# A change to a kernel

A Trainium2 kernel in Tile for eight cores. Each change is traced through the code before it is run; then its result is given, and at the end why.

## The inputs

From the reference program:

~~~python
kernel_name = 'mk_adaln_d1_jaxref_r4_a2eb44'
~~~

The reference program's inputs, by name, type and shape, before any split over the cores:

~~~text
L0_attn_x: bfloat16 [8, 1024, 256]
L0_attn_wq: bfloat16 [256, 256]
L0_attn_aq: bfloat16 [16, 256]
L0_attn_bq: bfloat16 [256, 16]
L0_attn_wk: bfloat16 [256, 256]
L0_attn_ak: bfloat16 [16, 256]
L0_attn_bk: bfloat16 [256, 16]
L0_attn_wv: bfloat16 [256, 256]
L0_attn_av: bfloat16 [16, 256]
L0_attn_bv: bfloat16 [256, 16]
L0_attn_wo: bfloat16 [256, 256]
L0_attn_ao: bfloat16 [16, 256]
L0_attn_bo: bfloat16 [256, 16]
L0_ffn_Wg: bfloat16 [4, 256]
L0_ffn_bg: bfloat16 [4]
L0_ffn_Wi: bfloat16 [1024, 256]
L0_ffn_Wo: bfloat16 [256, 1024]
L0_ffn_A: bfloat16 [4, 4, 256]
L0_ffn_B: bfloat16 [4, 1024, 4]
L0_c: bfloat16 [8, 256]
L0_wmod: bfloat16 [256, 1536]
~~~

## The kernel

This version passes the check below. Parts that the changes do not touch are left out, as marked.

~~~python
import concourse.bass as bass
from concourse import mybir
BF = mybir.dt.bfloat16
F32 = mybir.dt.float32
ALU = mybir.AluOpType
AF = mybir.ActivationFunctionType
AX = mybir.AxisListType
PSUM = bass.MemoryType.PSUM
CW = 256
ORDER = (1, 2, 0, 3)
FIN = [(2, 3), (4, 5), (0, 1), (6,), (7,)]
SHIFT = 24.0
HIGH = 100.0
LOW = 46.0
LAG = 2
# ... lines 16 to 18 left out
def kernel(tc, ins, outs):
# ... lines 20 to 23 left out
    def pool(*a, **k):
        p = tc.tile_pool(*a, **k)
        ctxs.append(p)
        return p.__enter__()
    cst = pool(name="cst", bufs=1)
    big = pool(name="big", bufs=1)
    wk_ = pool(name="work", bufs=2)
    pp = pool(name="pp", bufs=20)
    ps_c = pool(name="ps_c", bufs=1, space=PSUM)
    ps_a = pool(name="ps_a", bufs=7, space=PSUM)
    pe_cols = [0]
    def width(o):
        n = 1
# ... lines 37 to 42 stand in the diff
    def tr(o, i, idn):
        pe_cols[0] += width(o)
        return nc.tensor.transpose(o, i, idn)
    xs = big.tile([128, 8, 256], BF, name="xs")
    def ldx(a, b):
        nc.sync.dma_start(out=xs[:, a:b, :], in_=x[:, a * 128:b * 128].rearrange("o (t p) d -> p (o t) d", p=128))
    c2 = cst.tile([2, 128], BF, name="c2")
# ... lines 50 to 52 left out
    Aall = cst.tile([128, 256], BF, name="Aall")
    Ball = cst.tile([128, 2, 4, 32], BF, name="Ball")
    warm = cst.tile([1, 8], F32, name="warm")
# ... lines 56 to 66 stand in the diff
        i = "qkvo".index(n)
        eng.dma_start(out=Aall[32 * i:32 * i + 16, :], in_=ins["L0_attn_a" + n][:, :])
    def ldb(n, eng):
        i = "qkvo".index(n)
        eng.dma_start(out=Ball[:, :, i, 0:16], in_=ins["L0_attn_b" + n].rearrange("(t p) r -> p t r", p=128))
    def ldw(n):
        nc.sync.dma_start(out=wraw[n][:], in_=ins["L0_attn_w" + n].rearrange("(t p) d -> p t d", p=128))
    ldx(2, 4)
# ... lines 75 to 81 stand in the diff
    ldw("q")
    lda("q", nc.sync)
# ... lines 84 to 102 left out
    bgb = cst.tile([128, 4], BF, name="bgb")
    nc.sync.dma_start(out=bgb[:], in_=ins["L0_ffn_bg"][:].partition_broadcast(128))
    pj = cst.tile([128, 4], F32, name="pj")
    pmask = cst.tile([128, 2], F32, name="pmask")
    nc.gpsimd.memset(pj[:], 1.0)
    nc.gpsimd.affine_select(out=pj[:], in_=pj[:], pattern=[[-32, 4]], compare_op=ALU.is_ge, fill=0.0, base=0,
# ... lines 109 to 126 stand in the diff
                            channel_multiplier=1)
    nc.gpsimd.affine_select(out=bo[:], in_=bo[:], pattern=[[-128, 2], [16, 16]], compare_op=ALU.is_ge, fill=0.0, base=15,
# ... lines 129 to 131 left out
    nc.gpsimd.affine_select(out=neg[:], in_=neg[:], pattern=[[1, 128]], compare_op=ALU.is_ge, fill=0.0, base=-1,
# ... lines 133 to 135 left out
    nc.gpsimd.affine_select(out=negT[:], in_=negT[:], pattern=[[-1, 128]], compare_op=ALU.is_ge, fill=0.0, base=-1,
                            channel_multiplier=1)
# ... lines 138 to 164 stand in the diff
        for jj in range(2):
            for dt in range(2):
                for k in range(2):
                    for hl in range(2):
# ... lines 169 to 176 stand in the diff
    def ln_stats(src, ts):
        n = len(ts)
# ... lines 179 to 195 stand in the diff
        if act:
            pst = [ps_a.tile([128, 256], BF, name="lnps", tag="a") for _ in range(2)]
        else:
            ps = ps_a.tile([128, 2, 256], BF, name="lnps", tag="a")
            pst = [ps[:, dt] for dt in range(2)]
        for dt in range(2):
            for i in range(n):
                tr(pst[dt][:, i * 128:(i + 1) * 128], xn[:, i, dt * 128:(dt + 1) * 128], ident[:])
        for dt in range(2):
# ... lines 205 to 213 stand in the diff
        bt_ps = ps_a.tile([128, 256], BF, name="bt_ps", tag="a")
# ... lines 215 to 221 stand in the diff
        for dt in range(2):
            for ot in range(2):
                mm(ps[:, dt, ot * 128:(ot + 1) * 128], lhsT=wraw[n][:, ot, dt * 128:(dt + 1) * 128],
                                 rhs=ident[:], start=(dt + ot == 0), stop=False)
        for dt in range(2):
            mm(ps[:, dt, :], lhsT=Aall[32 * i:32 * i + 16, dt * 128:(dt + 1) * 128],
                             rhs=Bt[32 * i:32 * i + 16, :], start=False, stop=(dt == 1))
        WT[n] = big.tile([128, 2, 256], BF, name="WT" + n)
        return ps
    kX01 = [big.tile([128, 2, 512], BF, name=f"kX01{i}") for i in range(2)]
    kXc = {c: [big.tile([128, 2, 256], BF, name=f"kX{c}{i}") for i in range(2)] for c in (2, 3)}
    qXc = [[big.tile([128, 2, 256], BF, name=f"qX{c}{i}") for i in range(2)] for c in range(4)]
    def kx(par, kb):
        if kb < 4:
            return kX01[par][:, :, kb * 128:(kb + 1) * 128]
        return kXc[kb // 2][par][:, :, (kb % 2) * 128:(kb % 2 + 1) * 128]
    def qx(par, t):
        return qXc[t // 2][par][:, :, (t % 2) * 128:(t % 2 + 1) * 128]
    def proj_mm(p, n, mt, cols):
        for k in range(2):
            mm(p, lhsT=WT[n][:, k, mt * 128:(mt + 1) * 128], rhs=hT[:, k, cols], start=(k == 0), stop=(k == 1))
    def proj_v(c, act=False):
        p = ps_a.tile([128, 2, 256], F32, name="vp", tag="a")
        for mt in range(2):
            for k in range(2):
                mm(p[:, mt, :], lhsT=hT[:, k, c * CW + mt * 128:c * CW + (mt + 1) * 128],
# ... lines 248 to 256 stand in the diff
    def proj_f(n, c):
        p = ps_a.tile([128, 2, 256], F32, name=n + "p", tag="a")
# ... lines 259 to 265 stand in the diff
        for kb in [t] + list(range(t)):
            for jp in (0, 2):
                ps = [ps_a.tile([128, 4, 128], F32, name="Sn", tag="a") for _ in range(2)]
                if kb == t:
                    for p in ps:
                        mm(p[:], lhsT=ident[:], rhs=neg[:].unsqueeze(1).to_broadcast([128, 4, 128]), start=True, stop=False,
                           skip_group_check=True)
                for mt in range(2):
                    for par in range(2):
                        for j in (jp, jp + 1):
                            r = slice(32 * j, 32 * j + 32)
                            nc.tensor.matmul(ps[j - jp][:, 2 * mt + par, :], lhsT=qx(par, t)[r, mt, :],
# ... lines 278 to 288 stand in the diff
        set_rows(t, ps_a.tile([128, 2, 2, 128], BF, name="mnT", tag="a"))
        yield
# ... lines 291 to 304 stand in the diff
        for j in range(4):
            r = slice(32 * j, 32 * j + 32)
            for i in range(4):
                mt, par = divmod(i, 2)
                for b, k0 in enumerate(range(0, n, 512)):
                    ps, k1 = banks[b], min(n, k0 + 512)
                    for s0, tl in ((0, kX01), (512, kXc[2]), (768, kXc[3])):
                        a, e = max(k0, s0), min(k1, s0 + tl[0].shape[2])
                        if a < e:
                            nc.tensor.matmul(ps[:, a - k0:e - k0], lhsT=qx(par, t)[r, mt, :], rhs=tl[par][r, mt, a - s0:e - s0],
                                             start=True, stop=(e < n), skip_group_check=True)
                    if k1 == n:
# ... lines 317 to 327 stand in the diff
    kbs = cst.tile([16, 1], F32, name="kbs")
# ... lines 329 to 342 stand in the diff
        banks.append(ps_a.tile([128, 2, 2, 128], BF, name="mnT", tag="a"))
        with tc.If(rv > 0):
            for t in (2 * c, 2 * c + 1):
                exact_fallback(t, banks)
    def g_proj(c):
        ts = (2 * c, 2 * c + 1)
        mv, rs = ln_stats(xs, ts)
        yield
        yield
        xn = ln_norm(xs, ts, mv, rs)
        yield
        ln_tr(xn, ts, hT, 0)
# ... lines 355 to 368 stand in the diff
        ps = ps_a.tile([16, 2, 256], F32, name="nps", tag="a")
        for i, f in enumerate((sk, sq)):
# ... lines 371 to 378 stand in the diff
        flag_mm(c, vi)
        yield
        yield
    quads = []
    for c in ORDER:
        for t in (2 * c, 2 * c + 1):
            order = [t] + list(range(t))
            for n, kb in enumerate(order):
                quads.append((t, kb, n == 0, n == len(order) - 1))
    Sx, Px, cns, cxs = {}, {}, {}, [None]
    def q_scores(u):
        t, kb, first, last = quads[u]
        Sx[u] = [ps_a.tile([128, 2, 2, 128], F32, name="S", tag="a") for _ in range(4)]
        for jp in (0, 2):
            for mt in range(2):
                for par in range(2):
                    for j in (jp, jp + 1):
                        r = slice(32 * j, 32 * j + 32)
                        nc.tensor.matmul(Sx[u][j][:, mt, par, :], lhsT=kx(par, kb)[r, mt, :],
                                         rhs=qx(par, t)[r, mt, :], start=(kb != t or mt + par == 0), stop=(kb != t),
                                         skip_group_check=True)
        if kb == t:
            for j in range(4):
                mm(Sx[u][j][:].rearrange("p m r q -> p (m r) q"), lhsT=ident[:],
                   rhs=negT[:].unsqueeze(1).to_broadcast([128, 4, 128]), start=False, stop=True, skip_group_check=True)
    def q_exp(u):
        t, kb, first, last = quads[u]
        S = Sx.pop(u)
        Px[u] = []
# ... lines 408 to 414 stand in the diff
        if first:
            cxs[0] = ps_c.tile([128, 512], F32, name="cx")
        cx = cxs[0][:, 0:272].rearrange("p (j m r e) -> p j m r e", j=4, m=2, r=2)
        for j in range(4):
            for m in range(2):
                for par in range(2):
                    i = 2 * m + par
                    nc.tensor.matmul(cx[:, j, m, par, :], lhsT=Ps[j][:, i, :], rhs=Vc[kb // 2][:, kb % 2, 8 * m + 2 * j + par, :],
# ... lines 423 to 436 stand in the diff
    GAT = cst.tile([128, 2, 20], BF, name="GAT")
    BT = [big.tile([128, 8, 128], BF, name=f"BT{i}") for i in range(2)]
    flock = []
    half = [0]
    done = set()
# ... lines 442 to 448 stand in the diff
        for i, j in enumerate((2, 5)):
            gp = ps_a.tile([128, 256], F32, name="gp", tag="a")
            for k in range(2):
# ... lines 452 to 490 stand in the diff
            for j in range(4):
# ... lines 492 to 504 stand in the diff
    obs = [big.tile([128, len(f), 256], BF, name=f"ob{i}") for i, f in enumerate(FIN)]
    def dummy(n, w=512):
        d = ps_a.tile([128, 512], F32, name="warmup", tag="a")
        for _ in range(n):
            mm(d[:, 0:w], lhsT=ones[:, 0:128], rhs=ones[:, 0:w], start=True, stop=True)
    def g_finish(fi):
        ts = FIN[fi]
        n = len(ts)
        W = 128 * n
        tsl = slice(ts[0], ts[-1] + 1)
        hs = slice(ts[0] * 128, (ts[-1] + 1) * 128)
        tail = fi == len(FIN) - 1
# ... lines 517 to 519 left out
        while "out" not in done:
            yield
        cT = wk_.tile([128, 2, 256], BF, name="cT")
        ps2 = ps_a.tile([128, 2, 2, 128], BF, name="cps2", tag="a")
# ... lines 524 to 530 stand in the diff
        op = ps_a.tile([128, 2, 256], F32, name="op", tag="a")
        for i in range(n):
# ... lines 533 to 539 stand in the diff
        mv, rs = ln_stats(x2, ts)
        yield
        if not tail:
            yield
        xn = ln_norm(x2, ts, mv, rs)
        yield
        ln_tr(xn, ts, h2T, 4, act=tail)
        yield
        while "ffn" not in done:
            yield
        rp = ps_a.tile([128, 2, 20], F32, name="rp", tag="a")
# ... lines 551 to 560 left out
        def f_lora(ps, b, s):
            for f in range(nf):
                mm(ps[:, f, :], lhsT=BT[s][:, nf * b + f, :], rhs=lT[:, 0:W], start=False,
                                 stop=(f == nf - 1), skip_group_check=(s == 1))
        if tail:
            St = [ps_a.tile([128, nf, W], F32, name="Sf", tag="a") for _ in range(2)]
            for b in range(2):
                f_base(St[b], b)
            dummy(4)
# ... lines 570 to 623 stand in the diff
            yield
            while flock:
                yield
            flock.append(fi)
            for b in range(8 // nf):
                while half[0]:
                    yield
                ps = ps_a.tile([128, nf, W], F32, name="fps", tag="a")
# ... lines 632 to 642 stand in the diff
            for i in range(n):
                for jh in range(2):
                    for j in range(4 * jh, 4 * jh + 4):
                        mm(po[:, i, :], lhsT=rr[0][:, j, i * 128:(i + 1) * 128], rhs=WoT[:, j, :],
# ... lines 647 to 653 stand in the diff
                for b in range(2):
# ... lines 655 to 663 stand in the diff
                    po = ps_a.tile([128, 256], F32, name="po", tag="a")
                    pos.append(po)
                    for j in range(8):
# ... lines 667 to 680 stand in the diff
            mk_silu()
            mk_bt(0, 64)
            xn0 = ln_norm(xs, t0, *st0)
# ... lines 684 to 693 stand in the diff
            for ts, xn in ((t0, xn0), (t1, xn1)):
# ... lines 695 to 702 stand in the diff
                for i in range(2):
                    mm(hs_ps[:, dt:dt + 1], lhsT=xn1[:, i, dt * 128:(dt + 1) * 128], rhs=ones[:, 0:1], start=(i == 0), stop=(i == 1))
            dummy(2)
            kp = [ps_a.tile([128, 512], F32, name="kp", tag="a") for _ in range(2)]
            for mt in range(2):
                proj_mm(kp[mt][:], "k", mt, slice(0, 512))
            qp = [ps_a.tile([128, 256], F32, name="qp", tag="a") for _ in range(2)]
            for mt in range(2):
                proj_mm(qp[mt][:], "q", mt, slice(256, 512))
# ... lines 712 to 730 stand in the diff
            npq = ps_a.tile([16, 257], F32, name="npq", tag="a")
            for mt in range(2):
                mm(npq[:, 0:256], lhsT=bo[:, mt, :], rhs=sq0[:, mt, :], start=(mt == 0), stop=(mt == 1))
# ... lines 734 to 758 stand in the diff
            q_exp(0)
            proj_v(1)
# ... lines 761 to 767 left out
            q_scores(2)
            for i in range(2):
# ... lines 770 to 817 stand in the diff
                nc.sync.dma_start(out=out[:, t * 128:(t + 1) * 128, :].rearrange("r p d -> p r d"),
                                  in_=every[i][:, :, k * 256:(k + 1) * 256])
    for p in reversed(ctxs):
        p.__exit__(None, None, None)
~~~

## The check

Each version is built for the chip and then run in the instruction-level simulator with its race detector on. The run must end, and the outputs must be finite and agree with the reference within bounds. A version can fail by a data race, a semaphore race, a deadlock, NaN or inf, wrong values, a read of memory that it has not written, or a refusal by the build. The simulator fills memory that was never written with NaN and refuses most reads of bytes that still belong to an earlier tile. Tile gives a tile its slot at its first write; tiles of one tag take their slots in the order in which the code first writes them, while other ready work may be reordered; a deadlock over slots is found when the kernel is built. The race detector takes semaphore waits and drains, with what follows from them, as order. Queue order serves between TensorE's matmuls and transposes, except in the row-tile case below; on another engine it does not order a compute instruction's write after an earlier compute instruction's read, whatever the distance. It also counts as data races, when nothing orders them, two engines on one PSUM bank and 32-partition quadrant, reads included; two matmuls from different row tiles of one tiling mode into one bank and quadrant; and two Pool instructions in which different Q7 cores both read or both write the same 16 partitions, the cores being counted from each operand's start partition. A wait on an engine's compute instruction covers its earlier compute instructions. Most reads of SBUF or PSUM bytes last written under another tensor's name are refused, padding included.

## Change 1, to the kernel above

~~~diff
--- before.py
+++ after.py
@@ -37,6 +37,24 @@
         for d in o.shape[1:]:
             n *= d
         return n
+    now = [0.0]
+    free = {}
+    step_end = [0.0]
+    RATE = {"dve": (0.08, 1.05e-3), "pool": (0.15, 2.5e-3), "act": (0.06, 0.85e-3)}
+    class Eng:
+        def __init__(self, eng, key):
+            self.eng, self.key = eng, key
+        def __getattr__(self, name):
+            f = getattr(self.eng, name)
+            def call(*a, **k):
+                o = a[0] if a else k["out"]
+                n = width(a[1]) if name in ("tensor_reduce", "bn_stats") else width(o)
+                b, r = RATE[self.key]
+                free[self.key] = max(free.get(self.key, 0.0), now[0]) + b + r * n
+                step_end[0] = max(step_end[0], free[self.key])
+                return f(*a, **k)
+            return call
+    VE, GE, AE = Eng(nc.vector, "dve"), Eng(nc.gpsimd, "pool"), Eng(nc.scalar, "act")
     def mm(o, **k):
         pe_cols[0] += width(o)
         return nc.tensor.matmul(o, **k)
@@ -56,11 +74,11 @@
     ones = cst.tile([128, 512], BF, name="ones")
     ident = cst.tile([128, 128], BF, name="ident")
     zer = cst.tile([128, 240], BF, name="zer")
-    nc.vector.memset(zer[:], 0.0)
-    nc.vector.memset(Ball[:], 0.0)
-    nc.vector.memset(warm[:], 0.0)
-    nc.vector.memset(ones[:], 1.0)
-    nc.vector.memset(Aall[:], 0.0)
+    VE.memset(zer[:], 0.0)
+    VE.memset(Ball[:], 0.0)
+    VE.memset(warm[:], 0.0)
+    VE.memset(ones[:], 1.0)
+    VE.memset(Aall[:], 0.0)
     nc.gpsimd.affine_select(out=ident[:], in_=ones[:, 0:128], compare_op=ALU.is_equal, fill=0.0, base=0,
                             pattern=[[-1, 128]], channel_multiplier=1)
     def lda(n, eng):
@@ -75,7 +93,7 @@
     nc.sync.dma_start(out=c2[:], in_=ins["L0_c"].rearrange("o (k p) -> (o k) p", k=2))
     ldb("q", nc.scalar)
     ldb("k", nc.scalar)
-    nc.scalar.activation(warm[:], warm[:], AF.Exp)
+    AE.activation(warm[:], warm[:], AF.Exp)
     ldb("v", nc.scalar)
     ldb("o", nc.scalar)
     nc.sync.dma_start(out=wmod[:, :, 0:512], in_=wsrc[:, :, 0:512])
@@ -109,18 +127,18 @@
                             channel_multiplier=1)
     nc.gpsimd.affine_select(out=pj[:], in_=pj[:], pattern=[[32, 4]], compare_op=ALU.is_ge, fill=0.0, base=15,
                             channel_multiplier=-1)
-    nc.vector.tensor_reduce(pmask[:, 0:1], pj[:], AX.X, ALU.add)
-    nc.vector.tensor_scalar(pmask[:, 1:2], pmask[:, 0:1], -1.0, 1.0, ALU.mult, ALU.add)
+    VE.tensor_reduce(pmask[:, 0:1], pj[:], AX.X, ALU.add)
+    VE.tensor_scalar(pmask[:, 1:2], pmask[:, 0:1], -1.0, 1.0, ALU.mult, ALU.add)
     inj = cst.tile([128, 2], F32, name="inj")
     ij = cst.tile([128, 2, 4], F32, name="ij")
     nc.gpsimd.memset(ij[:], 1.0)
     nc.gpsimd.affine_select(out=ij[:], in_=ij[:], pattern=[[16, 2], [-32, 4]], compare_op=ALU.is_equal, fill=0.0, base=-16,
                             channel_multiplier=1)
-    nc.vector.tensor_reduce(inj[:], ij[:], AX.X, ALU.add)
+    VE.tensor_reduce(inj[:], ij[:], AX.X, ALU.add)
     injq = cst.tile([128, 2], F32, name="injq")
-    nc.vector.tensor_scalar(injq[:], inj[:], -4.0 * SHIFT, None, ALU.mult)
+    VE.tensor_scalar(injq[:], inj[:], -4.0 * SHIFT, None, ALU.mult)
     notinj = cst.tile([128, 2], F32, name="notinj")
-    nc.vector.tensor_scalar(notinj[:], inj[:], -1.0, 1.0, ALU.mult, ALU.add)
+    VE.tensor_scalar(notinj[:], inj[:], -1.0, 1.0, ALU.mult, ALU.add)
     bo = cst.tile([128, 2, 16], BF, name="bo")
     nc.gpsimd.memset(bo[:], 1.0)
     nc.gpsimd.affine_select(out=bo[:], in_=bo[:], pattern=[[128, 2], [-16, 16]], compare_op=ALU.is_ge, fill=0.0, base=0,
@@ -138,27 +156,27 @@
     mn = cst.tile([128, 2, 2, 128], BF, name="mn")
     nc.gpsimd.memset(mn[:], 0.0)
     thr = cst.tile([128, 4, 4], F32, name="thr")
-    nc.vector.memset(thr[:], 1.2e-38)
+    VE.memset(thr[:], 1.2e-38)
     for e in range(1, 4):
-        nc.vector.memset(thr[:, e, 0:e], 0.0)
+        VE.memset(thr[:, e, 0:e], 0.0)
     mhalf = cst.tile([128, 2], F32, name="mhalf")
-    nc.vector.memset(mhalf[:], -0.5)
+    VE.memset(mhalf[:], -0.5)
     Vc = [big.tile([128, 2, 16, 17], BF, name=f"V{c}") for c in range(4)]
     lo_t = [cst.tile([128, len(f), 128], BF, name=f"lo{i}") for i, f in enumerate(FIN)]
     Bp2 = [cst.tile([128, 8, 128], BF, name=f"Bp2{i}") for i in range(2)]
     sT = cst.tile([128, 2, 2], BF, name="sT")
     def mk_silu():
         th = cst.tile([2, 128], F32, name="th")
-        nc.scalar.activation(th[:], c2[:], AF.Tanh, scale=0.5)
+        AE.activation(th[:], c2[:], AF.Tanh, scale=0.5)
         sl = cst.tile([2, 128], F32, name="sl")
-        nc.vector.scalar_tensor_tensor(sl[:], th[:], 1.0, c2[:], ALU.add, ALU.mult)
+        VE.scalar_tensor_tensor(sl[:], th[:], 1.0, c2[:], ALU.add, ALU.mult)
         sl2 = cst.tile([2, 2, 128], BF, name="sl2")
-        nc.vector.tensor_scalar(sl2[:, 0, :], sl[:], 0.5, None, ALU.mult)
-        nc.vector.scalar_tensor_tensor(sl2[:, 1, :], sl[:], 0.5, sl2[:, 0, :], ALU.mult, ALU.subtract)
+        VE.tensor_scalar(sl2[:, 0, :], sl[:], 0.5, None, ALU.mult)
+        VE.scalar_tensor_tensor(sl2[:, 1, :], sl[:], 0.5, sl2[:, 0, :], ALU.mult, ALU.subtract)
         sT_ps = ps_a.tile([128, 4], BF, name="sT_ps", tag="a")
         for hl in range(2):
             tr(sT_ps[:, 2 * hl:2 * hl + 2], sl2[:, hl, :], ident[0:2, 0:2])
-        nc.vector.tensor_copy(sT[:], sT_ps[:].rearrange("p (a b) -> p a b", a=2))
+        VE.tensor_copy(sT[:], sT_ps[:].rearrange("p (a b) -> p a b", a=2))
     modc = cst.tile([128, 8], F32, name="modc")
     def mod_cols(first, col0):
         ps = ps_a.tile([128, 4], F32, name="modps", tag="a")
@@ -169,8 +187,8 @@
                         mm(ps[:, 2 * jj + dt:2 * jj + dt + 1],
                                          lhsT=wmod[:, k, (first + jj) * 256 + dt * 128:(first + jj) * 256 + dt * 128 + 128],
                                          rhs=sT[:, hl, k:k + 1], start=(k + hl == 0), stop=(k + hl == 2))
-        nc.vector.tensor_copy(modc[:, col0:col0 + 2], ps[:, 0:2])
-        nc.vector.tensor_scalar(modc[:, col0 + 2:col0 + 4], ps[:, 2:4], 1.0, None, ALU.add)
+        VE.tensor_copy(modc[:, col0:col0 + 2], ps[:, 0:2])
+        VE.tensor_scalar(modc[:, col0 + 2:col0 + 4], ps[:, 2:4], 1.0, None, ALU.add)
     hT = big.tile([128, 2, 1024], BF, name="hT")
     h2T = big.tile([128, 2, 1024], BF, name="h2T")
     x2 = big.tile([128, 8, 256], F32, name="x2")
@@ -179,17 +197,17 @@
         mv = wk_.tile([128, 2, 2], F32, name="mv", bufs=4)
         for i, t in enumerate(ts):
             st = wk_.tile([128, 6], F32, name="st", bufs=4)
-            nc.vector.bn_stats(st[:], src[:, t, :])
-            nc.vector.bn_aggr(mv[:, i, :], st[:])
+            VE.bn_stats(st[:], src[:, t, :])
+            VE.bn_aggr(mv[:, i, :], st[:])
         ve = wk_.tile([128, 2], F32, name="ve", bufs=4)
-        nc.gpsimd.tensor_scalar(ve[:, 0:n], mv[:, 0:n, 1], 1.0, 1e-5, ALU.mult, ALU.add)
+        GE.tensor_scalar(ve[:, 0:n], mv[:, 0:n, 1], 1.0, 1e-5, ALU.mult, ALU.add)
         rs = wk_.tile([128, 2], F32, name="rs", bufs=4)
-        nc.gpsimd.tensor_tensor(rs[:, 0:n], ve[:, 0:n], mhalf[:, 0:n], ALU.pow)
+        GE.tensor_tensor(rs[:, 0:n], ve[:, 0:n], mhalf[:, 0:n], ALU.pow)
         return mv, rs
     def ln_norm(src, ts, mv, rs):
         xn = wk_.tile([128, 2, 256], BF, name="xn", bufs=4)
         for i, t in enumerate(ts):
-            nc.vector.tensor_scalar(xn[:, i, :], src[:, t, :], mv[:, i, 0:1], rs[:, i:i + 1], ALU.subtract, ALU.mult)
+            VE.tensor_scalar(xn[:, i, :], src[:, t, :], mv[:, i, 0:1], rs[:, i:i + 1], ALU.subtract, ALU.mult)
         return xn
     def ln_tr(xn, ts, dst, mcol, act=False):
         n = len(ts)
@@ -205,9 +223,9 @@
             sc, bi = modc[:, mcol + 2 + dt:mcol + 3 + dt], modc[:, mcol + dt:mcol + dt + 1]
             o = dst[:, dt, ts[0] * 128:(ts[-1] + 1) * 128]
             if act and dt == 1:
-                nc.scalar.activation(o, pst[dt][:, 0:128 * n], AF.Identity, scale=sc, bias=bi)
+                AE.activation(o, pst[dt][:, 0:128 * n], AF.Identity, scale=sc, bias=bi)
             else:
-                nc.vector.tensor_scalar(o, pst[dt][:, 0:128 * n], sc, bi, ALU.mult, ALU.add)
+                VE.tensor_scalar(o, pst[dt][:, 0:128 * n], sc, bi, ALU.mult, ALU.add)
     Bt = cst.tile([128, 256], BF, name="Bt")
     WT = {}
     def mk_bt(lo, hi):
@@ -215,7 +233,7 @@
         for ot in range(2):
             tr(bt_ps[lo:hi, ot * 128:(ot + 1) * 128],
                                 Ball[:, ot, lo // 32:hi // 32].rearrange("p a b -> p (a b)"), ident[:])
-        nc.scalar.mul(Bt[lo:hi], bt_ps[lo:hi], 1.0 / 16.0)
+        AE.mul(Bt[lo:hi], bt_ps[lo:hi], 1.0 / 16.0)
     def mkw(n):
         i = "qkvo".index(n)
         ps = ps_a.tile([128, 2, 256], F32, name="wps", tag="a")
@@ -248,9 +266,9 @@
                    rhs=WT["v"][:, k, :], start=(k == 0), stop=(k == 1))
         o, i = Vc[c][:, :, :, 0:16], p[:].rearrange("p t (h d) -> p t h d", d=16)
         if act:
-            nc.scalar.copy(o, i)
+            AE.copy(o, i)
         else:
-            nc.vector.tensor_copy(o, i)
+            VE.tensor_copy(o, i)
     def split(dst, src, ic, eng):
         for par in range(2):
             eng.tensor_scalar(dst[par][:], src[:], pmask[:, par:par + 1], ic[:, par:par + 1], ALU.mult, ALU.add)
@@ -259,7 +277,7 @@
         for mt in range(2):
             proj_mm(p[:, mt, :], n, mt, slice(c * CW, (c + 1) * CW))
         f = wk_.tile([128, 2, 256], BF, name=n + "f")
-        nc.vector.tensor_copy(f[:], p[:])
+        VE.tensor_copy(f[:], p[:])
         return f
     def g_exact(t):
         mx = wk_.tile([128, 4, 4], F32, name="mx")
@@ -278,11 +296,11 @@
                                              rhs=kx(par, kb)[r, mt, :], start=(kb != t), stop=True, skip_group_check=True)
                 for j in (jp, jp + 1):
                     if kb == t:
-                        nc.vector.tensor_reduce(mx[:, j, :], ps[j - jp][:], AX.X, ALU.max)
+                        VE.tensor_reduce(mx[:, j, :], ps[j - jp][:], AX.X, ALU.max)
                     else:
                         m2 = wk_.tile([128, 4], F32, name="m2")
-                        nc.vector.tensor_reduce(m2[:], ps[j - jp][:], AX.X, ALU.max)
-                        nc.vector.tensor_tensor(mx[:, j, :], mx[:, j, :], m2[:], ALU.max)
+                        VE.tensor_reduce(m2[:], ps[j - jp][:], AX.X, ALU.max)
+                        VE.tensor_tensor(mx[:, j, :], mx[:, j, :], m2[:], ALU.max)
                 yield
         set_nat(mx)
         yield
@@ -291,14 +309,14 @@
     def set_nat(mx):
         for par in range(2):
             o = mn[:, par].rearrange("p m (j r) -> p m j r", r=32)[:, :, :, 16 * (1 - par)]
-            nc.vector.tensor_scalar(o, mx[:].rearrange("p j (m r) -> p m j r", r=2)[:, :, :, par], 4.0 * SHIFT, -1.0,
+            VE.tensor_scalar(o, mx[:].rearrange("p j (m r) -> p m j r", r=2)[:, :, :, par], 4.0 * SHIFT, -1.0,
                                     ALU.add, ALU.mult)
     def set_rows(t, ps):
         for par in range(2):
             for mt in range(2):
                 tr(ps[:, par, mt, :], mn[:, par, mt, :], ident[:])
         for par in range(2):
-            nc.vector.scalar_tensor_tensor(qx(par, t), qx(par, t), notinj[:, par:par + 1], ps[:, par], ALU.mult, ALU.add)
+            VE.scalar_tensor_tensor(qx(par, t), qx(par, t), notinj[:, par:par + 1], ps[:, par], ALU.mult, ALU.add)
     def exact_fallback(t, banks):
         mx = wk_.tile([128, 4, 4], F32, name="mx")
         n = (t + 1) * 128
@@ -317,11 +335,11 @@
                         nc.tensor.matmul(ps[:, n - 128 - k0:n - k0], lhsT=ident[:], rhs=neg[:], start=False, stop=True,
                                          skip_group_check=True)
                     if b == 0:
-                        nc.vector.tensor_reduce(mx[:, j, i:i + 1], ps[:, 0:k1 - k0], AX.X, ALU.max)
+                        VE.tensor_reduce(mx[:, j, i:i + 1], ps[:, 0:k1 - k0], AX.X, ALU.max)
                     else:
                         m2 = wk_.tile([128, 4], F32, name="m2")
-                        nc.vector.tensor_reduce(m2[:, 0:1], ps[:, 0:k1 - k0], AX.X, ALU.max)
-                        nc.vector.tensor_tensor(mx[:, j, i:i + 1], mx[:, j, i:i + 1], m2[:, 0:1], ALU.max)
+                        VE.tensor_reduce(m2[:, 0:1], ps[:, 0:k1 - k0], AX.X, ALU.max)
+                        VE.tensor_tensor(mx[:, j, i:i + 1], mx[:, j, i:i + 1], m2[:, 0:1], ALU.max)
         set_nat(mx)
         set_rows(t, banks[2])
     kmx = cst.tile([16, 1], F32, name="kmx")
@@ -329,14 +347,14 @@
     flg = {c: cst.tile([1, 1], mybir.dt.int32, name=f"flg{c}") for c in (1, 2, 3)}
     def flag(c, qm):
         kc = wk_.tile([16, 1], F32, name="kc")
-        nc.vector.scalar_tensor_tensor(kc[:], kmx[:], 1.0 / (16.0 * HIGH * HIGH), kbs[:], ALU.mult, ALU.max)
+        VE.scalar_tensor_tensor(kc[:], kmx[:], 1.0 / (16.0 * HIGH * HIGH), kbs[:], ALU.mult, ALU.max)
         vi = wk_.tile([16, 1], BF, name="vi")
-        nc.vector.tensor_scalar(vi[:], qm, kc[:], 1.0, ALU.mult, ALU.is_ge)
+        VE.tensor_scalar(vi[:], qm, kc[:], 1.0, ALU.mult, ALU.is_ge)
         return vi
     def flag_mm(c, vi):
         ps = ps_a.tile([1, 1], F32, name="vps", tag="a")
         mm(ps[:], lhsT=vi[:], rhs=ones[0:16, 0:1], start=True, stop=True)
-        nc.vector.tensor_copy(flg[c][:], ps[:])
+        VE.tensor_copy(flg[c][:], ps[:])
     def guard(c):
         rv = nc.values_load(flg[c][0:1, 0:1], min_val=0, max_val=16)
         banks = [ps_a.tile([128, 512], F32, name="Sn", tag="a") for _ in range(2)]
@@ -355,14 +373,14 @@
         yield
         kf = proj_f("k", c)
         sk = wk_.tile([128, 2, 256], BF, name="sk")
-        nc.gpsimd.tensor_tensor(sk[:], kf[:], kf[:], ALU.mult)
-        yield
-        split(kXc[c], kf, inj, nc.vector)
+        GE.tensor_tensor(sk[:], kf[:], kf[:], ALU.mult)
+        yield
+        split(kXc[c], kf, inj, VE)
         qf = proj_f("q", c)
         sq = wk_.tile([128, 2, 256], BF, name="sq")
-        nc.gpsimd.tensor_tensor(sq[:], qf[:], qf[:], ALU.mult)
-        yield
-        split(qXc[c], qf, injq, nc.gpsimd)
+        GE.tensor_tensor(sq[:], qf[:], qf[:], ALU.mult)
+        yield
+        split(qXc[c], qf, injq, GE)
         proj_v(c)
         yield
         yield
@@ -371,8 +389,8 @@
             for mt in range(2):
                 mm(ps[:, i, :], lhsT=bo[:, mt, :], rhs=f[:, mt, :], start=(mt == 0), stop=(mt == 1))
         nm = wk_.tile([16, 2], F32, name="nm")
-        nc.vector.tensor_reduce(nm[:], ps[:], AX.X, ALU.max)
-        nc.vector.tensor_tensor(kmx[:], kmx[:], nm[:, 0:1], ALU.max)
+        VE.tensor_reduce(nm[:], ps[:], AX.X, ALU.max)
+        VE.tensor_tensor(kmx[:], kmx[:], nm[:, 0:1], ALU.max)
         vi = flag(c, nm[:, 1:2])
         yield
         yield
@@ -408,7 +426,7 @@
         for j in range(4):
             P = pp.tile([128, 4, 128], BF, name="P")
             Px[u].append(P)
-            nc.scalar.activation(P[:], S[j][:].rearrange("p m r q -> p (m r) q"), AF.Exp, scale=0.25)
+            AE.activation(P[:], S[j][:].rearrange("p m r q -> p (m r) q"), AF.Exp, scale=0.25)
     def q_pv(u):
         t, kb, first, last = quads[u]
         Ps = Px.pop(u)
@@ -423,14 +441,14 @@
                                      start=(first and j + i == 0), stop=(last and j + i == 6), skip_group_check=True)
         if last:
             rc = wk_.tile([128, 4, 2, 2], F32, name="rc")
-            nc.vector.reciprocal(rc[:], cx[:, :, :, :, 16])
-            cn = cns[t] = wk_.tile([128, 2, 4, 2, 16], BF, name="cn", bufs=4)
+            VE.reciprocal(rc[:], cx[:, :, :, :, 16])
+            cn = cns[t] = wk_.tile([128, 2, 4, 2, 16], BF, name="cn", bufs=8)
             for m in range(2):
-                nc.vector.tensor_tensor(cn[:, m], cx[:, :, m, :, 0:16],
+                VE.tensor_tensor(cn[:, m], cx[:, :, m, :, 0:16],
                                         rc[:, :, m].unsqueeze(3).to_broadcast([128, 4, 2, 16]), ALU.mult)
             for i, f in enumerate(FIN):
                 if f[-1] == t:
-                    gens.append(g_finish(i))
+                    add(g_finish(i), 10 + i)
     gsb = cst.tile([128, 2, 256], F32, name="gsb")
     WiT = big.tile([128, 2, 8, 128], BF, name="WiT")
     WoT = big.tile([128, 8, 256], BF, name="WoT")
@@ -442,7 +460,7 @@
     def g_prep():
         mod_cols(3, 4)
         srep = cst.tile([128, 2, 2, 128], BF, name="srep")
-        nc.gpsimd.tensor_copy(srep[:], sT[:].unsqueeze(3).to_broadcast([128, 2, 2, 128]))
+        GE.tensor_copy(srep[:], sT[:].unsqueeze(3).to_broadcast([128, 2, 2, 128]))
         yield
         yield
         graw = cst.tile([128, 512], F32, name="graw")
@@ -452,39 +470,39 @@
                 for hl in range(2):
                     mm(gp[:], lhsT=srep[:, hl, k, :], rhs=wmod[:, k, j * 256:(j + 1) * 256],
                        start=(k + hl == 0), stop=(k + hl == 2))
-            nc.scalar.copy(graw[:, i * 256:(i + 1) * 256], gp[:])
+            AE.copy(graw[:, i * 256:(i + 1) * 256], gp[:])
             yield
         yield
         gm = cst.tile([128, 512], F32, name="gm")
         sg = cst.tile([128, 512], F32, name="sg")
         ga_ = gsb[:].rearrange("p a b -> p (a b)")
-        nc.gpsimd.tensor_scalar(gm[:], graw[:], 0.25, None, ALU.max)
-        nc.gpsimd.tensor_scalar(sg[:], graw[:], 0.0, None, ALU.is_ge)
-        nc.gpsimd.tensor_scalar(ga_, graw[:], -0.25, None, ALU.min)
-        nc.gpsimd.tensor_tensor(gm[:], gm[:], ga_, ALU.subtract)
-        nc.gpsimd.tensor_tensor(gm[:], gm[:], sg[:], ALU.mult)
-        nc.gpsimd.tensor_tensor(ga_, ga_, gm[:], ALU.add)
+        GE.tensor_scalar(gm[:], graw[:], 0.25, None, ALU.max)
+        GE.tensor_scalar(sg[:], graw[:], 0.0, None, ALU.is_ge)
+        GE.tensor_scalar(ga_, graw[:], -0.25, None, ALU.min)
+        GE.tensor_tensor(gm[:], gm[:], ga_, ALU.subtract)
+        GE.tensor_tensor(gm[:], gm[:], sg[:], ALU.mult)
+        GE.tensor_tensor(ga_, ga_, gm[:], ALU.add)
         for _ in range(4):
             yield
         ps = mkw("o")
-        nc.vector.tensor_tensor(WT["o"][:], ps[:], gsb[:, 0:1, :].to_broadcast([128, 2, 256]), ALU.mult)
+        VE.tensor_tensor(WT["o"][:], ps[:], gsb[:, 0:1, :].to_broadcast([128, 2, 256]), ALU.mult)
         done.add("out")
         yield
         for k in range(2):
             ps = ps_a.tile([128, 8, 128], BF, name="wips", tag="a")
             for j in range(8):
                 tr(ps[:, j, :], WiS[:, j, k * 128:(k + 1) * 128], ident[:])
-            nc.vector.tensor_copy(WiT[:, k], ps[:])
+            VE.tensor_copy(WiT[:, k], ps[:])
             yield
         ps = ps_a.tile([128, 2, 128], BF, name="gaps", tag="a")
         for k in range(2):
             tr(ps[:, k, :], GA[:, k * 128:(k + 1) * 128], ident[:])
-        nc.vector.tensor_copy(GAT[:], ps[:, :, 0:20])
+        VE.tensor_copy(GAT[:], ps[:, :, 0:20])
         Bs = Bf[:].rearrange("p e j r -> p j e r")
         v4 = lambda i, o0: Bp2[i][:, :, o0:o0 + 16].rearrange("p j (e r) -> p j e r", r=4)
-        nc.gpsimd.tensor_copy(v4(0, 0), Bs)
-        nc.gpsimd.tensor_copy(v4(1, 16), Bs)
-        nc.gpsimd.tensor_scalar(v4(1, 0), Bs, -1.0, None, ALU.mult)
+        GE.tensor_copy(v4(0, 0), Bs)
+        GE.tensor_copy(v4(1, 16), Bs)
+        GE.tensor_scalar(v4(1, 0), Bs, -1.0, None, ALU.mult)
         yield
         for jh in range(2):
             ps = ps_a.tile([128, 4, 256], BF, name="wops", tag="a")
@@ -492,13 +510,13 @@
                 for t in range(2):
                     src = WoS[:, t, :].rearrange("p (q j) -> p j q", j=8)[:, jh * 4 + j, :]
                     tr(ps[:, j, t * 128:(t + 1) * 128], src, ident[:])
-            nc.vector.tensor_tensor(WoT[:, jh * 4:(jh + 1) * 4, :], ps[:], gsb[:, 1:2, :].to_broadcast([128, 4, 256]), ALU.mult)
+            VE.tensor_tensor(WoT[:, jh * 4:(jh + 1) * 4, :], ps[:], gsb[:, 1:2, :].to_broadcast([128, 4, 256]), ALU.mult)
             yield
         for i in range(2):
             ps = ps_a.tile([128, 8, 128], BF, name="btps", tag="a")
             for j in range(8):
                 tr(ps[:, j, :], Bp2[i][:, j, :], ident[:])
-            nc.vector.tensor_copy(BT[i][:], ps[:])
+            VE.tensor_copy(BT[i][:], ps[:])
             yield
         done.add("ffn")
     every = [big.tile([128, 8, 256 * len(f)], BF, name=f"ev{i}") for i, f in enumerate(FIN)]
@@ -524,7 +542,7 @@
         for i, t in enumerate(ts):
             for k in range(2):
                 tr(ps2[:, k, i, :], cns[t][:, k].rearrange("p j r d -> p (j r d)"), ident[:])
-        nc.vector.tensor_copy(cT[:, :, 0:W], ps2[:, :, 0:n].rearrange("p k t q -> p k (t q)"))
+        VE.tensor_copy(cT[:, :, 0:W], ps2[:, :, 0:n].rearrange("p k t q -> p k (t q)"))
         if tail:
             dummy(2)
         yield
@@ -533,7 +551,7 @@
             for k in range(2):
                 mm(op[:, i, :], lhsT=cT[:, k, i * 128:(i + 1) * 128], rhs=WT["o"][:, k, :],
                                  start=(k == 0), stop=(k == 1))
-        nc.vector.tensor_tensor(x2[:, tsl, :], op[:, 0:n], xs[:, tsl, :], ALU.add)
+        VE.tensor_tensor(x2[:, tsl, :], op[:, 0:n], xs[:, tsl, :], ALU.add)
         if tail:
             dummy(12)
         yield
@@ -570,54 +588,54 @@
         sh = [128, n, 4]
         R = wk_.tile([128, 2, 20], F32, name="R", bufs=3)
         L = wk_.tile([128, 2, 4], F32, name="L")
-        nc.vector.tensor_tensor(L[:, 0:n], rp[:, 0:n, 0:4], bgb[:].unsqueeze(1).to_broadcast(sh), ALU.add)
-        nc.vector.tensor_copy(R[:, 0:n, 4:20], rp[:, 0:n, 4:20])
+        VE.tensor_tensor(L[:, 0:n], rp[:, 0:n, 0:4], bgb[:].unsqueeze(1).to_broadcast(sh), ALU.add)
+        VE.tensor_copy(R[:, 0:n, 4:20], rp[:, 0:n, 4:20])
         Ln = L[:, 0:n]
         D = wk_.tile([128, 2, 4, 4], F32, name="D")
-        nc.vector.tensor_tensor(D[:, 0:n], Ln.unsqueeze(2).to_broadcast([128, n, 4, 4]),
+        VE.tensor_tensor(D[:, 0:n], Ln.unsqueeze(2).to_broadcast([128, n, 4, 4]),
                                 Ln.unsqueeze(3).to_broadcast([128, n, 4, 4]), ALU.subtract)
         m1 = wk_.tile([128, 2], F32, name="m1")
-        nc.vector.tensor_reduce(m1[:, 0:n], Ln, AX.X, ALU.max)
-        nc.vector.tensor_tensor(D[:, 0:n], D[:, 0:n], thr[:].unsqueeze(1).to_broadcast([128, n, 4, 4]), ALU.is_ge)
+        VE.tensor_reduce(m1[:, 0:n], Ln, AX.X, ALU.max)
+        VE.tensor_tensor(D[:, 0:n], D[:, 0:n], thr[:].unsqueeze(1).to_broadcast([128, n, 4, 4]), ALU.is_ge)
         d = wk_.tile([128, 2, 4], F32, name="d")
-        nc.vector.tensor_tensor(d[:, 0:n], Ln, m1[:, 0:n].unsqueeze(2).to_broadcast(sh), ALU.subtract)
+        VE.tensor_tensor(d[:, 0:n], Ln, m1[:, 0:n].unsqueeze(2).to_broadcast(sh), ALU.subtract)
         rank = wk_.tile([128, 2, 4], F32, name="rank")
-        nc.vector.tensor_reduce(rank[:, 0:n], D[:, 0:n], AX.X, ALU.add)
+        VE.tensor_reduce(rank[:, 0:n], D[:, 0:n], AX.X, ALU.add)
         ex = wk_.tile([128, 2, 2, 4], F32, name="ex")
         if tail:
-            nc.scalar.activation(ex[:, 0, 0:n], d[:, 0:n], AF.Exp)
+            AE.activation(ex[:, 0, 0:n], d[:, 0:n], AF.Exp)
         lo = lo_t[fi]
         rk4 = rank[:, 0:n].unsqueeze(3).to_broadcast([128, n, 4, 4])
         low = R[:, 0:n, 4:20].rearrange("p t (e r) -> p t e r", r=4)
         for s in range(2):
-            nc.vector.scalar_tensor_tensor(lo[:, :, 16 * s:16 * s + 16].rearrange("p t (e r) -> p t e r", r=4), rk4, float(s),
+            VE.scalar_tensor_tensor(lo[:, :, 16 * s:16 * s + 16].rearrange("p t (e r) -> p t e r", r=4), rk4, float(s),
                                            low, ALU.is_equal, ALU.mult)
         yield
         if not tail:
             yield
-            nc.scalar.activation(ex[:, 0, 0:n], d[:, 0:n], AF.Exp)
+            AE.activation(ex[:, 0, 0:n], d[:, 0:n], AF.Exp)
         lps = ps_a.tile([128, 2, 128], BF, name="lps", tag="a")
         for i in range(n):
             tr(lps[:, i, :], lo[:, i, :], ident[:])
         lT = wk_.tile([128, 256], BF, name="lT")
-        nc.vector.tensor_copy(lT[:, 0:W], lps[:, 0:n].rearrange("p t q -> p (t q)"))
-        nc.vector.scalar_tensor_tensor(ex[:, 1, 0:n], rank[:, 0:n], 1.0, ex[:, 0, 0:n], ALU.is_equal, ALU.mult)
+        VE.tensor_copy(lT[:, 0:W], lps[:, 0:n].rearrange("p t q -> p (t q)"))
+        VE.scalar_tensor_tensor(ex[:, 1, 0:n], rank[:, 0:n], 1.0, ex[:, 0, 0:n], ALU.is_equal, ALU.mult)
         zr = wk_.tile([128, 2, 2], F32, name="zr", bufs=3)
-        nc.vector.tensor_reduce(zr[:, :, 0:n], ex[:, :, 0:n], AX.X, ALU.add)
+        VE.tensor_reduce(zr[:, :, 0:n], ex[:, :, 0:n], AX.X, ALU.add)
         w = wk_.tile([128, 2, 2], F32, name="w", bufs=3)
-        nc.vector.reciprocal(w[:, 0, 0:n], zr[:, 0, 0:n])
+        VE.reciprocal(w[:, 0, 0:n], zr[:, 0, 0:n])
         if tail:
-            nc.vector.tensor_tensor(w[:, 1, 0:n], w[:, 0, 0:n], zr[:, 1, 0:n], ALU.mult)
+            VE.tensor_tensor(w[:, 1, 0:n], w[:, 0, 0:n], zr[:, 1, 0:n], ALU.mult)
         else:
             rrep = wk_.tile([128, 2, 128], BF, name="rrep")
             for i in range(n):
-                nc.vector.tensor_scalar(rrep[:, i, :], ones[:, 0:128], zr[:, 1, i:i + 1], None, ALU.mult)
+                VE.tensor_scalar(rrep[:, i, :], ones[:, 0:128], zr[:, 1, i:i + 1], None, ALU.mult)
             yield
             rb_ps = ps_a.tile([128, 256], F32, name="rb_ps", tag="a")
             for i in range(n):
                 mm(rb_ps[:, i * 128:(i + 1) * 128], lhsT=rrep[:, i, :], rhs=ident[:], start=True, stop=True)
             rb = wk_.tile([128, 256], BF, name="rb")
-            nc.vector.tensor_copy(rb[:, 0:W], rb_ps[:, 0:W])
+            VE.tensor_copy(rb[:, 0:W], rb_ps[:, 0:W])
             rbb = rb[:, 0:W].unsqueeze(1).to_broadcast([128, nf, W])
         rr = [wk_.tile([128, 8, W], BF, name=f"rr{s}{n}") for s in range(2)]
         if not tail:
@@ -632,11 +650,11 @@
                 js = slice(nf * b, nf * b + nf)
                 f_base(ps, b)
                 f_lora(ps, b, 0)
-                nc.vector.tensor_scalar(rr[0][:, js, :], ps[:], 0.0, None, ALU.max)
+                VE.tensor_scalar(rr[0][:, js, :], ps[:], 0.0, None, ALU.max)
                 yield
                 f_lora(ps, b, 1)
-                nc.vector.scalar_tensor_tensor(rr[1][:, js, :], ps[:], 0.0, rbb, ALU.max, ALU.mult)
-                nc.gpsimd.tensor_tensor(rr[0][:, js, :], rr[0][:, js, :], rr[1][:, js, :], ALU.add)
+                VE.scalar_tensor_tensor(rr[1][:, js, :], ps[:], 0.0, rbb, ALU.max, ALU.mult)
+                GE.tensor_tensor(rr[0][:, js, :], rr[0][:, js, :], rr[1][:, js, :], ALU.add)
                 yield
             yield
             po = ps_a.tile([128, 2, 256], F32, name="po", tag="a")
@@ -647,7 +665,7 @@
                                          start=(j == 0), stop=(j == 7))
                     yield
             for i in range(n):
-                nc.vector.scalar_tensor_tensor(obs[fi][:, i, :], po[:, i, :], w[:, 0, i:i + 1], x2[:, ts[i], :], ALU.mult, ALU.add)
+                VE.scalar_tensor_tensor(obs[fi][:, i, :], po[:, i, :], w[:, 0, i:i + 1], x2[:, ts[i], :], ALU.mult, ALU.add)
             flock.pop()
         else:
             for s in range(2):
@@ -655,9 +673,9 @@
                     f_lora(St[b], b, s)
                     o = rr[s][:, nf * b:nf * b + nf, :]
                     if (s + b) % 2 == 0:
-                        nc.scalar.activation(o, St[b][:], AF.Relu)
+                        AE.activation(o, St[b][:], AF.Relu)
                     else:
-                        nc.vector.tensor_scalar(o, St[b][:], 0.0, None, ALU.max)
+                        VE.tensor_scalar(o, St[b][:], 0.0, None, ALU.max)
             for i in range(n):
                 pos = []
                 for s in range(2):
@@ -667,14 +685,13 @@
                         mm(po[:], lhsT=rr[s][:, j, i * 128:(i + 1) * 128], rhs=WoT[:, j, :],
                                          start=(j == 0), stop=(j == 7))
                 tm = wk_.tile([128, 256], F32, name="tm")
-                nc.vector.scalar_tensor_tensor(tm[:], pos[0][:], w[:, 0, i:i + 1], x2[:, ts[i], :], ALU.mult, ALU.add)
-                nc.vector.scalar_tensor_tensor(obs[fi][:, i, :], pos[1][:], w[:, 1, i:i + 1], tm[:], ALU.mult, ALU.add)
+                VE.scalar_tensor_tensor(tm[:], pos[0][:], w[:, 0, i:i + 1], x2[:, ts[i], :], ALU.mult, ALU.add)
+                VE.scalar_tensor_tensor(obs[fi][:, i, :], pos[1][:], w[:, 1, i:i + 1], tm[:], ALU.mult, ALU.add)
         cc.remote_dma_broadcast_einops(every[fi][:], obs[fi][:].rearrange("p t d -> p (t d)"), remote_sem=cc.sems[fi],
                                        repeat="R p f -> S p R f")
     E = mybir.EngineType
     with tc.collective(replica_groups=[list(range(8))], shared_outs=[e[:] for e in every], sems=len(FIN)) as cc:
         with tc.manual_schedule(engines={E.PE, E.Activation, E.DVE, E.Pool}):
-            gens = []
             t0, t1 = (2, 3), (0, 1)
             dummy(9)
             st0 = ln_stats(xs, t0)
@@ -684,10 +701,10 @@
             mod_cols(0, 0)
             dummy(2)
             psq = mkw("q")
-            nc.scalar.copy(WT["q"][:], psq[:])
+            AE.copy(WT["q"][:], psq[:])
             st1 = ln_stats(xs, t1)
             psk = mkw("k")
-            nc.vector.tensor_copy(WT["k"][:], psk[:])
+            VE.tensor_copy(WT["k"][:], psk[:])
             dummy(2)
             xn1 = ln_norm(xs, t1, *st1)
             pst = [ps_a.tile([128, 512], BF, name="lnps", tag="a") for _ in range(2)]
@@ -695,8 +712,8 @@
                 for dt in range(2):
                     for i, t in enumerate(ts):
                         tr(pst[dt][:, t * 128:(t + 1) * 128], xn[:, i, dt * 128:(dt + 1) * 128], ident[:])
-            nc.vector.tensor_scalar(hT[:, 0, 0:512], pst[0][:], modc[:, 2:3], modc[:, 0:1], ALU.mult, ALU.add)
-            nc.scalar.activation(hT[:, 1, 0:512], pst[1][:], AF.Identity, scale=modc[:, 3:4], bias=modc[:, 1:2])
+            VE.tensor_scalar(hT[:, 0, 0:512], pst[0][:], modc[:, 2:3], modc[:, 0:1], ALU.mult, ALU.add)
+            AE.activation(hT[:, 1, 0:512], pst[1][:], AF.Identity, scale=modc[:, 3:4], bias=modc[:, 1:2])
             mk_bt(64, 128)
             hs_ps = ps_a.tile([128, 2], F32, name="hs_ps", tag="a")
             for dt in range(2):
@@ -712,19 +729,19 @@
             sk0 = cst.tile([128, 2, 512], BF, name="sk0")
             sq0 = cst.tile([128, 2, 256], BF, name="sq0")
             hb = cst.tile([128, 2], F32, name="hb")
-            nc.vector.scalar_tensor_tensor(hb[:], hs_ps[:], 1.0 / 256.0, modc[:, 2:4], ALU.mult, ALU.mult)
+            VE.scalar_tensor_tensor(hb[:], hs_ps[:], 1.0 / 256.0, modc[:, 2:4], ALU.mult, ALU.mult)
             hbb = cst.tile([128, 2], BF, name="hbb")
-            nc.vector.tensor_tensor(hbb[:], hb[:], modc[:, 0:2], ALU.add)
+            VE.tensor_tensor(hbb[:], hb[:], modc[:, 0:2], ALU.add)
             for d, s_ in ((sk0, kp), (sq0, qp)):
                 for mt in (1, 0):
-                    nc.scalar.activation(d[:, mt, :], s_[mt][:], AF.Square)
+                    AE.activation(d[:, mt, :], s_[mt][:], AF.Square)
             kb_ps = ps_a.tile([128, 2], F32, name="kb_ps", tag="a")
             for mt in range(2):
                 for k in range(2):
                     mm(kb_ps[:, mt:mt + 1], lhsT=WT["k"][:, k, mt * 128:(mt + 1) * 128], rhs=hbb[:, k:k + 1],
                        start=(k == 0), stop=(k == 1))
             skb = cst.tile([128, 2], BF, name="skb")
-            nc.scalar.activation(skb[:], kb_ps[:], AF.Square)
+            AE.activation(skb[:], kb_ps[:], AF.Square)
             nps = ps_a.tile([16, 512], F32, name="nps", tag="a")
             for mt in range(2):
                 mm(nps[:], lhsT=bo[:, mt, :], rhs=sk0[:, mt, :], start=(mt == 0), stop=(mt == 1))
@@ -734,25 +751,25 @@
             for mt in range(2):
                 mm(npq[:, 256:257], lhsT=bo[:, mt, :], rhs=skb[:, mt:mt + 1], start=(mt == 0), stop=(mt == 1))
             for par in range(2):
-                nc.scalar.activation(kX01[par][:, 1, :], kp[1][:], AF.Identity, scale=pmask[:, par:par + 1],
+                AE.activation(kX01[par][:, 1, :], kp[1][:], AF.Identity, scale=pmask[:, par:par + 1],
                                      bias=inj[:, par:par + 1])
-            nc.vector.tensor_reduce(kmx[:], nps[:], AX.X, ALU.max)
+            VE.tensor_reduce(kmx[:], nps[:], AX.X, ALU.max)
             qm = cst.tile([16, 1], F32, name="qm")
-            nc.vector.tensor_reduce(qm[:], npq[:, 0:256], AX.X, ALU.max)
-            nc.vector.tensor_scalar(kbs[:], npq[:, 256:257], 1.0 / (16.0 * LOW * LOW), None, ALU.mult)
+            VE.tensor_reduce(qm[:], npq[:, 0:256], AX.X, ALU.max)
+            VE.tensor_scalar(kbs[:], npq[:, 256:257], 1.0 / (16.0 * LOW * LOW), None, ALU.mult)
             vi = flag(1, qm[:])
             for par in range(2):
-                nc.vector.tensor_scalar(kX01[par][:, 0, :], kp[0][:], pmask[:, par:par + 1], inj[:, par:par + 1],
+                VE.tensor_scalar(kX01[par][:, 0, :], kp[0][:], pmask[:, par:par + 1], inj[:, par:par + 1],
                                         ALU.mult, ALU.add)
-                nc.scalar.activation(qXc[1][par][:, 1, :], qp[1][:], AF.Identity, scale=pmask[:, par:par + 1],
+                AE.activation(qXc[1][par][:, 1, :], qp[1][:], AF.Identity, scale=pmask[:, par:par + 1],
                                      bias=injq[:, par:par + 1])
                 if par == 0:
                     flag_mm(1, vi)
             for par in range(2):
-                nc.vector.tensor_scalar(qXc[1][par][:, 0, :], qp[0][:], pmask[:, par:par + 1], injq[:, par:par + 1],
+                VE.tensor_scalar(qXc[1][par][:, 0, :], qp[0][:], pmask[:, par:par + 1], injq[:, par:par + 1],
                                         ALU.mult, ALU.add)
             psv = mkw("v")
-            nc.scalar.copy(WT["v"][:], psv[:])
+            AE.copy(WT["v"][:], psv[:])
             dummy(2)
             guard(1)
             q_scores(0)
@@ -770,48 +787,69 @@
                 nc.gpsimd.memset(Bp2[i][:], 0.0)
             for i in range(len(FIN)):
                 nc.gpsimd.memset(lo_t[i][:], 0.0)
-            def phase():
+            gens = []
+            def add(g, pr):
+                gens.append([pr, now[0], g])
+                gens.sort(key=lambda e: e[0])
+            def step(e):
+                step_end[0] = now[0]
+                try:
+                    next(e[2])
+                    e[1] = step_end[0] + 0.3
+                except StopIteration:
+                    gens.remove(e)
+            def phase(budget=1e9):
+                c0 = pe_cols[0]
+                fin = [e for e in gens if e[0] >= 10][2:]
                 for e in list(gens):
-                    try:
-                        next(e)
-                    except StopIteration:
-                        gens.remove(e)
+                    if e not in fin and e[1] <= now[0] and pe_cols[0] - c0 < budget:
+                        step(e)
+            def drain(g):
+                for e in list(gens):
+                    if e[2] is g:
+                        while e in gens:
+                            now[0] = max(now[0], e[1])
+                            step(e)
             def g_zero():
                 qf = proj_f("q", 0)
                 yield
                 yield
-                split(qXc[0], qf, injq, nc.gpsimd)
+                split(qXc[0], qf, injq, GE)
                 for t in (0, 1):
                     yield from g_exact(t)
             pjg = {2: g_proj(2), 0: g_zero(), 3: g_proj(3)}
-            gens += [pjg[2], g_prep()]
+            free.update(dve=1.0, pool=3.0, act=0.0)
+            add(pjg[2], 0)
+            add(g_prep(), 5)
             first_q = {c: min(i for i, q in enumerate(quads) if q[0] // 2 == c) for c in ORDER}
             PAD = 1900
             for u in range(2, len(quads) + LAG):
-                pe_cols[0] = 0
+                t_start, c_start = now[0], pe_cols[0]
+                free["act"] = max(free["act"], now[0])
                 if u < len(quads):
                     q_exp(u)
-                phase()
+                phase(900)
                 for c in ORDER[1:]:
                     if u + 2 == first_q[c]:
-                        for _ in pjg[c]:
-                            pass
-                        if pjg[c] in gens:
-                            gens.remove(pjg[c])
+                        drain(pjg[c])
                         if c == 2:
-                            gens += [pjg[0], pjg[3]]
+                            add(pjg[0], 1)
+                            add(pjg[3], 2)
                     if u + 1 == first_q[c] and c != 0:
                         guard(c)
                 if u + 1 < len(quads):
                     q_scores(u + 1)
                 q_pv(u - LAG)
+                now[0] += 0.95
                 half[0] = 1
-                phase()
+                phase(900)
                 half[0] = 0
-                while u < len(quads) and pe_cols[0] < PAD and not quads[u - LAG][3]:
+                while u < len(quads) and pe_cols[0] - c_start < PAD and not quads[u - LAG][3]:
                     mm(cxs[0][:, 272:512], lhsT=ones[:, 0:128], rhs=zer[:], start=False, stop=False, skip_group_check=True)
+                now[0] = max(now[0] + 0.95, free["act"] - 0.5, t_start + 1.2 + (pe_cols[0] - c_start) / 2200.0)
             while gens:
                 phase()
+                now[0] += 0.5
         for i, f in enumerate(FIN):
             cc.wait_inc(cc.sems[i], 16, acquire=[every[i][:]])
             for k, t in enumerate(f):
~~~

### Trace

1. Hunks in order.
- New `now`, `free`, `step_end`, `RATE` and `Eng`: Python bookkeeping around engine calls.
- Nearly all following hunks rename `nc.vector/gpsimd/scalar` to `VE/GE/AE`, with the same operands.
- `cn` goes from `bufs=4` to `bufs=8`, and `gens.append(g_finish(i))` becomes `add(g_finish(i), 10 + i)`.
- `gens = []` moves down, next to `add`, `step`, `phase(budget)` and `drain`.
- The main loop changes which generator steps run in which phase, gives priorities, holds back finishers beyond two, and computes padding from `c_start`. Affected: emission order on PE, Activation, DVE and Pool; tags `a` (7 banks), `cx` (1), and the `wk_` tags.

2. Do the wrappers forward faithfully? `call` ends in `return f(*a, **k)` on the original engine, so operands and engines stay. `o = a[0] if a else k["out"]`: every renamed call passes its output first, as in `VE.memset(zer[:], 0.0)`. `width` needs only `.shape[1:]`, which `mm` already takes of such slices. For `tensor_reduce`, `a[1]` is the input, always positional. `__getattr__` fires only for missing names, so `self.eng` does not recurse. GpSimd receives only `kf`, `qf`, `mv`, `graw`, `sT`, `Bf`, `rr` and similar SBUF tiles, so no PSUM operand reaches it.

3. Are names bound before use? `q_pv` uses `add` and `gens`; its first printed call is `q_pv(u - LAG)` at u=2, after both are bound. Lines 761 to 767 are left out. `pjg` is made before `add(pjg[2], 0)`. `free["act"]` exists through `free.update(...)`. `now[0]` is 0 there, since nothing earlier advances it.

4. Does each loop end? `step` removes an entry on `StopIteration`; `drain` raises `now[0]` to `e[1]`, and `g_proj`/`g_zero` wait on no flag, so draining ends. The padding loop adds 240 columns a trip toward 1900. In `while gens`, `now[0] += 0.5` makes each `e[1]` due, the budget is 1e9, and `half[0]` is 0. A finisher waiting on "out" or "ffn" depends on `g_prep`, at priority 5 and never in `fin`. Could a `flock` holder be frozen by `fin`? Finishers arrive as i = 0,1,2,3,4, because ORDER (1,2,0,3) completes t=3,5,1,6,7 in that sequence. Later entries sort behind, so a started finisher stays among the first two.

5. Are projections emitted before their readers? Quads: chunk 1 has 3+4=7, chunk 2 has 5+6=11, chunk 0 has 1+2=3, chunk 3 has 7+8=15; total 36. `first_q` is 2:7, 0:18, 3:21. `u + 2 == first_q[c]` drains `pjg[2]` at u=5, `pjg[0]` at u=16, `pjg[3]` at u=19. `q_scores(7)` is at u=6, `q_scores(18)` at u=17, `q_scores(21)` at u=20; guards come at u=6 and u=20, after the flags. So `kXc`, `qXc`, `Vc` and `flg` are written first. `kmx` is updated by `g_proj(2)` then `g_proj(3)`, since the latter is added only after the former drains.

6. `mn` is shared by `g_exact` and the guard's `exact_fallback`. Could guard(2) fall between `set_nat` and `set_rows` of `g_zero`? `g_zero` is added at u=5 mid-iteration; it gets at most phase two of u=5 and phase one of u=6, two steps. `set_nat` for t=0 comes after the projection, two yields and two `jp` yields. guard(3) at u=20 follows the drain at u=16. No overlap.

7. PSUM slots: can delayed steps overfill tag `a`? Among the tiles newly held longer is `fps`, which stays open from its first half to its second; a missed `e[1]` or the 900-column budget may carry it through one more `q_scores`. In phase two four S tiles are live. `flock.append(fi)` lets one non-tail finisher in, and it holds either `fps` or `po`, not both, as `po` is first written after the last `fps` read and `flock.pop()` follows `po`'s reads. That is 4+1. Transient demand is at most two: `g_exact`'s pair `Sn`. 4+1+2 = 7, exactly the pool. Other steps (`proj_f`, `lnps`, `wips`, `lps`, `rb_ps`, `cps2` then `op`) use one bank and read it within the step. Whether `rp` spans a yield hangs on lines 551 to 560, left out; they are untouched.

8. Guard at u=20 with `fps` carried: 3 guard tiles plus 1, while S(20) was already read by `q_exp(20)` in order: 4 of 7. Then four S tiles: 5. The tail begins at the last `q_pv` (u=37) when no S is live: `St` 2, `rp` 1, dummy 1, plus another finisher's one: 5. `ln_tr(act=True)` takes 2 before `St`. `pos` takes 2 after or beside `St`, plus 1: at most 5. All within seven, so each engine, following one program order, never needs a bank released only by later code.

9. SBUF tags at `bufs=2` include `cT`, `d`, `lT`, `ex`, `rank`, `rb`, `rrep`, `rr{s}{n}`. The slice `[2:]` caps active finishers at two, each holding one. If finisher 1 ends before 0, the freed slot serves finisher 2. `mv`, `rs`, `xn` have 4 for at most one projection and two finishers. `qf` is held by `g_zero` and `g_proj(3)`: two. `cn` now has eight slots for eight t, so held-back finishers cannot starve `cns`; with 4 the hold-back could have. Growth is 4 × 512 B = 2 KiB per partition; the total cannot be formed from the printed lines.

10. Values under the new order: `modc[:, 4:8]` is written in `g_prep`'s first step, and `ln_tr(..., 4)` comes after `"out" in done`. `WiT`, `WoT`, `GAT` and `BT` are covered by "ffn". `f_lora(ps, b, 1)` adds onto `fps` after the DVE relu read; between the halves no other tile owns that bank. The PSUM page of the Trainium skill ties a `first_mm` clear to one bank and its quadrants, so other groups' starts leave these bits alone.

11. Padding writes `cxs[0][:, 272:512]` with `start=False` after `q_pv`, and is skipped when `quads[u - LAG][3]`, so DVE's reads of `cx` are followed only by a new `cx`. For u<36 the index u-2 is valid. The condition is the same apart from the `c_start` base.

12. Broadcasts may be emitted in another order, but `cc.sems[fi]`, `obs[fi]` and `every[fi]` are separate for each finisher and every core traces the same order. The waits `cc.wait_inc(cc.sems[i], 16, ...)` stay one per buffer, so the increments do not mix.

13. Weighing: no fault found. The riskiest new access is the second-half use of a carried `fps` bank beside four S tiles and `g_exact`'s pair, closed by `while flock: yield` with `flock.append(fi)`, which keeps the count at seven. Residual risk lies in left-out lines and the exact seven-bank fit. The forecast is that the version passes.

Verdict before the run: it passes the check (chance of passing: 85 in 100).

### Result

The version passed the check.

## Why change 1 passed

A near version deadlocked:

~~~text
concourse.bass_interp.DeadlockException: Deadlock detected!
Tile cT_3049 (needed by I-3053, InstTensorCopy from kernel.py::55) is waiting for a slot of tag 'cT' (without tag= or offset=, a tile's tag is its name) of pool 'work' (bufs=2); all of that tag's slots are held by cT_2579, cT_2686.
If the tiles on a line above must be live at the same time, raise bufs= for their tag or give some of them another tag.
Core 0, ins I-3334, InstReciprocal from kernel.py::55 deadlocked waiting for instruction I-3053, InstTensorCopy from kernel.py::55 to start in instruction I-3334
[cut]
~~~

From that version to this one:

~~~diff
--- before.py
+++ after.py
@@ -801,6 +801,7 @@
             def phase(budget=1e9):
                 c0 = pe_cols[0]
+                fin = [e for e in gens if e[0] >= 10][2:]
                 for e in list(gens):
-                    if e[1] <= now[0] and pe_cols[0] - c0 < budget:
+                    if e not in fin and e[1] <= now[0] and pe_cols[0] - c0 < budget:
                         step(e)
             def drain(g):
@@ -818,4 +819,5 @@
                     yield from g_exact(t)
             pjg = {2: g_proj(2), 0: g_zero(), 3: g_proj(3)}
+            free.update(dve=1.0, pool=3.0, act=0.0)
             add(pjg[2], 0)
             add(g_prep(), 5)
~~~

The place most easily broken is the two-slot tag `cT`, a rule of the code: `wk_ = pool(name="work", bufs=2)`.

A finisher writes `cT` in one step and yields. The matmuls into `op`, which read it, are emitted only when it is stepped again. `step` postpones that with `e[1] = step_end[0] + 0.3`, where `step_end` follows the modelled engine backlog. A newcomer gets `e[1] = now[0]` in `add`, so it is due at once.

In the near version a third finisher could therefore reach its `cT` copy while two others still awaited their `op` step. The message shows this: `cT_3049` waits, `cT_2579` and `cT_2686` hold both slots, and I-3334, InstReciprocal (likely the `rc` one in `q_pv`), waits for I-3053 to start. The slots' readers likely stand later in the fixed order.

Here `fin = [e for e in gens if e[0] >= 10][2:]` with `e not in fin` lets only the two earliest listed finishers step, one `cT` each. When one ends, its `cT` readers are already emitted. Finishers arrive as 0, 1, 2, 3, 4, so none that has started is pushed out.

`free.update(dve=1.0, pool=3.0, act=0.0)` overwrites the setup's modelled backlog. It lowers the DVE figure, which can shorten the delay before the `op` step, and the Activation figure; it raises the Pool figure, which the four small `GE` calls of the setup's two `ln_stats` had brought to about 0.6. Only the cap bounds the count; either line alone was not run.

On a chip. No chip run of this version is shown, and a pass in the simulator leaves that open.

The trace in hindsight. The forecast was right. 

Step 9 decided it: "The slice `[2:]` caps active finishers at two, each holding one", against `bufs=2`. Step 4's arrival order 0, 1, 2, 3, 4 supports it. Neither described how a newly added finisher overtakes delayed ones, and step 13 ranked the `fps` bank above `cT`, the tag that actually blocked in the near version.

Step 7 left `rp` to lines left out, and step 3 noted lines left out before the main loop; step 9 could not total SBUF. The pass settles these doubts for this build: slots suffice and space fits. Step 9's remark that four `cn` slots could starve was not run.

To carry over. When a scheduler may step generators out of turn, count how many can hold a tile of one tag across a yield, and compare that with the tag's `bufs`. Look for the line that caps the count whatever the timing model says.
